# A change to a kernel

A Trainium2 kernel in raw Bass. Each change is traced through the code before it is run; then its result is given, and at the end why.

## The inputs

From the reference program:

~~~python
kernel_name = 'mk_seq_postln_d2_jaxref_r8_9afc93'
~~~

The reference program's inputs, by name, type and shape:

~~~text
L0_attn_hidden_states: float32 [4, 512, 256]
L0_attn_w_qkv: float32 [256, 768]
L0_attn_b_qkv: float32 [768]
L0_attn_w_out: float32 [256, 256]
L0_attn_b_out: float32 [256]
L0_ffn_amp_w: float32 [256, 256]
L0_ffn_amp_b: float32 [256]
L0_ffn_ph_w: float32 [256, 256]
L0_ffn_ph_b: float32 [256]
L0_ffn_ent_w: float32 [2, 256, 1024]
L0_ffn_ent_b: float32 [2, 1024]
L0_ffn_ent_pw: float32 [2, 1024, 256]
L0_ffn_ent_pb: float32 [2, 256]
L0_ffn_path_w: float32 [2, 2, 256, 256]
L0_ffn_path_b: float32 [2, 2, 256]
L0_ffn_phase: float32 [2, 2, 256]
L0_ffn_ln3_g: float32 [2, 256]
L0_ffn_ln3_b: float32 [2, 256]
L0_ffn_ln4_g: float32 [2, 256]
L0_ffn_ln4_b: float32 [2, 256]
L1_attn_cos: float32 [512, 16]
L1_attn_sin: float32 [512, 16]
L1_attn_Wq: float32 [256, 256]
L1_attn_Wk: float32 [256, 256]
L1_attn_Wv: float32 [256, 256]
L1_attn_Wo: float32 [256, 256]
L1_ffn_W1: float32 [6, 1024, 256]
L1_ffn_B1: float32 [6, 1024]
L1_ffn_W2: float32 [6, 256, 1024]
L1_ffn_B2: float32 [6, 256]
L1_ffn_LN_G: float32 [5, 256]
L1_ffn_LN_B: float32 [5, 256]
~~~

## The kernel

This version passes the check below. Parts that the changes do not touch are left out, as marked.

~~~python
from contextlib import ExitStack
import numpy as np
import concourse.bass as bass
from concourse import mybir
ALU = mybir.AluOpType
ACT = mybir.ActivationFunctionType
F32 = mybir.dt.float32
F32R = mybir.dt.float32r
I32 = mybir.dt.int32
P = 128
B, S, D = 4, 512, 256
RT = S // P
KC = D // P
NT = B * RT
H, DH = 16, 16
PAIRS = H // 2
SLOT = 64
# ... lines 18 to 111 left out
def sb(stack, nc, name, shape, dt=F32):
# ... lines 113 to 115 left out
def build(nc, A, out):
    g = Shared()
    top = ExitStack()
    with top:
        g.ps = top.enter_context(nc.psum_tensor("ps", [P, 8, 512], F32))
        g.ident = sb(top, nc, "ident", [P, P])
        g.ident_r = sb(top, nc, "ident_r", [P, P], F32R)
        g.xT_h = sb(top, nc, "xT_h", [P, B, KC, S], F32R)
        g.xT_l = sb(top, nc, "xT_l", [P, B, KC, S], F32R)
# ... lines 125 to 143 left out
        g.x3_dram = nc.dram_tensor("x3_kept", (B, S, D), F32, kind="Internal").ap()
# ... lines 145 to 167 left out
def prep(nc, A, g):
    ps, ident, pre = g.ps, g.ident, g.pre
    stack = ExitStack()
    with stack:
# ... lines 172 to 186 left out
        rows = bias_rows.shape[0]
# ... lines 188 to 263 left out
        def _(pe):
            for l in range(2):
# ... lines 266 to 274 left out
                if l == 0:
                    pe.wait_ge(s["small_in"], 96 + 16 * 2 * (STAGES - 1))
                    pe.transpose(ps[:, 0, 0:rows], bias_rows[:, :], ident[0:rows, 0:rows]).then_inc(s["p_bias"], 1)
# ... lines 278 to 292 left out
        def _(v):
# ... lines 294 to 300 left out
            before = phase
            for c in TWO_PI:
                chain.step(v.scalar_tensor_tensor(turn, sin_full, -c, before,
                                                  ALU.mult, ALU.add))
                chain.settle()
                before = turn
# ... lines 307 to 312 left out
            v.tensor_copy(g.bias_col[:, :], ps[:, 0, 0:rows]).then_inc(s["v_bias"], 1)
# ... lines 314 to 357 left out
                chain.settle()
                v.sem_inc(s["v_prod"], 1)
                v.wait_ge(s["a_split"], n + 1)
                if st == 0:
                    chain.step(v.tensor_tensor(g.stage_w_l[:, st, :, :], dst[:, :, :],
                                               g.stage_w_h[:, st, :, :].bitcast(F32), ALU.subtract))
                else:
                    for c in range(KC):
                        ins = v.scalar_tensor_tensor(g.stage_w_l[:, st, c, :], dst[:, c, :], row_gain(st, c),
                                                     g.stage_w_h[:, st, c, :].bitcast(F32), ALU.mult, ALU.subtract)
                    chain.step(ins)
            chain.settle()
            v.wait_ge(s["p_fold"], STAGES - 1)
            v.tensor_tensor(stage_c[:, 1:STAGES, :], stage_c[:, 1:STAGES, :], folded, ALU.add
                            ).then_inc(s["v_c"], 1)
            v.wait_ge(s["a_split"], STAGES + 1)
# ... lines 374 to 380 stand in the diff
           (4, 0, "stack", (2, 0)), (4, 1, "project", (2, 2)), (4, 2, "stack", (2, 1)),
           (5, 0, "project", (2, 3)), (5, 1, "stack", (2, 2)), (5, 3, "stack", (2, 3)),
           (6, 0, "project", (3, 0)), (6, 1, "project", (3, 1)), (6, 2, "next_T", 0),
           (7, 0, "project", (3, 2)), (7, 1, "next_T", 1), (7, 3, "project", (3, 3)))
HIGH_AT = {(0, 0): (1, 1), (0, 2): (1, 2), (1, 1): (1, 3), (3, 2): (2, 0), (4, 0): (2, 1), (4, 3): (2, 2),
           (5, 2): (2, 3), (7, 2): (3, 0)}
LOW_AT = {(0, 1): (1, 1), (0, 3): (1, 2), (1, 2): (1, 3), (3, 3): (2, 0), (4, 1): (2, 1), (5, 0): (2, 2),
          (5, 3): (2, 3), (7, 3): (3, 0)}
VALUES_AT = {(0, 3): ((1, 0), (1, 1)), (1, 0): ((1, 2),), (1, 1): ((1, 3),),
             (4, 3): ((2, 0), (2, 1)), (5, 0): ((2, 2),), (5, 2): ((2, 3),)}
PREVIOUS = ("att_T", "out", "next_T")
AFTER = [(kind, n) for kind in PREVIOUS for n in range(2)]
BEFORE = [("project", (2, 0)), ("project", (2, 1)), ("stack", (2, 0)), ("project", (2, 2)),
          ("stack", (2, 1)), ("project", (2, 3)), ("stack", (2, 2)), ("stack", (2, 3))]
def of_entry(when, half):
    return half == 1 or when != "last"
def work_table(when):
    table = {}
    for p, r, kind, arg in WORK_AT:
        if kind in PREVIOUS:
            used = when != "first"
        else:
            used = when != "last" if kind == "x_T" else of_entry(when, arg[0])
        if used:
            table[p, r] = (kind, arg)
    return table
def group_at(p, r, when):
    return r == RT - 1 and p % 2 == 0 and (p > 0 or when != "first")
def exchange_list(when):
    table, uses = work_table(when), []
# ... lines 411 to 418 stand in the diff
                uses.append(("group", p // 2 - 1))
    return uses
class Uses:
    def __init__(self, before, per_entry, after):
        self.before, self.after = before, after
        self.lists = {when: per_entry(when) for when in ("first", "loop", "last")}
    def number(self, i, when, key):
        if when == "before":
            return self.before.index(key) + 1
        if when == "first":
            return len(self.before) + self.lists["first"].index(key) + 1
        start = len(self.before) + len(self.lists["first"])
        if when == "after":
            return start + (B - 2) * len(self.lists["loop"]) + len(self.lists["last"]) + self.after.index(key) + 1
# ... lines 433 to 439 stand in the diff
    GROUPS = H // 4
    UH = H // 2
    UC = 3 * D // 2
    UP = UH // 2
    COLS = [S - P * i for i in range(RT)]
    OFF = [sum(COLS[:i]) for i in range(RT)]
# ... lines 446 to 452 stand in the diff
        wout_h = sb(stack, nc, "wout_h", [P, KC, D], F32R)
        wout_l = sb(stack, nc, "wout_l", [P, KC, D], F32R)
        q_mask = sb(stack, nc, "q_mask", [P, S])
        rope = sb(stack, nc, "rope", [P, 2, RT, 4])
        b_qkv = sb(stack, nc, "b_qkv", [P, 3 * D])
        b_out = sb(stack, nc, "b_out", [P, D])
        x_h = sb(stack, nc, "x_h", [P, KC, S], F32R)
        x_l = sb(stack, nc, "x_l", [P, KC, S], F32R)
        att_h = sb(stack, nc, "att_h", [P, KC, S], F32R)
        att_l = sb(stack, nc, "att_l", [P, KC, S], F32R)
        qkv = sb(stack, nc, "qkv", [P, RT, UC])
        turned = sb(stack, nc, "turned", [P, 2, 2 * UH * 4])
        q_stack = sb(stack, nc, "q_stack", [P, UH, SLOT], F32R)
        k_stack = sb(stack, nc, "k_stack", [P, UH, SLOT], F32R)
        qT = sb(stack, nc, "qT", [P, PAIRS, S], F32R)
        kT = sb(stack, nc, "kT", [P, PAIRS, S], F32R)
        val = sb(stack, nc, "val", [P, RT, H, 2 * DH])
        out_T = sb(stack, nc, "out_T", [P, S])
        neg_max = sb(stack, nc, "neg_max", [P, P], F32R)
        top_score = sb(stack, nc, "top_score", [P, 2, 2 * RT])
        neg_rows = sb(stack, nc, "neg_rows", [2 * RT, 2, P], F32R)
        probs = sb(stack, nc, "probs", [P, 2, 2, sum(COLS)])
        inv = sb(stack, nc, "inv", [P, RT, 4])
        att = sb(stack, nc, "att", [P, RT, D])
        flat = probs[:, :, :, :].rearrange("p a b c -> p (a b c)")
        raw_qkv = flat[:, 0:KC * 3 * D].rearrange("p (c n) -> p c n", c=KC)
        raw_out = flat[:, KC * 3 * D:KC * 4 * D].rearrange("p (c n) -> p c n", c=KC)
        x_dram = A["L0_attn_hidden_states"].rearrange("b (t p) d -> p b t d", p=P)
        work, outputs, exchange = ps[:, 5, :], ps[:, 6, :], ps[:, 7, :]
        block = stack.enter_context(nc.Block())
        def tile_number(i, half, t):
            return RT * (2 * i + half) + t
        def entries(eng, entry):
            entry(0, "first")
# ... lines 487 to 492 stand in the diff
            if not isinstance(count, int) or count > 0:
                eng.wait_ge(sem, count)
        @block.sync
        def _(sp):
            sp.dma_start(x_in, x_dram[:, 0, :, :]).then_inc(s["x_in"], 16)
            sp.dma_start(ident[:, :], A["c_ident"]).then_inc(s["const_in"], 16)
            sp.dma_start(q_mask[:, :], A["c_qmask"]).then_inc(s["const_in"], 16)
            sp.dma_start(rope[:, :, :, :], A["c_rope"]).then_inc(s["const_in"], 16)
            sp.dma_start(b_qkv[:, :], A["L0_attn_b_qkv"].unsqueeze(0).broadcast_to([P, 3 * D])
                         ).then_inc(s["const_in"], 16)
            sp.dma_start(b_out[:, :], A["L0_attn_b_out"].unsqueeze(0).broadcast_to([P, D])
                         ).then_inc(s["const_in"], 16)
            sp.dma_start(x_res, x_dram[:, 0, :, :]).then_inc(s["xres_in"], 16)
            sp.dma_start(g.w2_raw[:, :, :], A["L0_ffn_ent_w_T"][0].rearrange("(c p) n -> p c n", p=P)
                         ).then_inc(g.pre["w2_in"], 16)
# ... lines 508 to 514 stand in the diff
                    sp.dma_start(qT[row:row + 1, p, :].bitcast(F32).rearrange("o (t c) -> o t c", t=RT),
                                 neg_rows[o * RT:(o + 1) * RT, p % 2, :].bitcast(F32)
                                 ).then_inc(s[f"m_row{p % 2}"], 16)
            def entry(i, when):
                if when != "last":
                    sp.wait_ge(s["v_xT"], i + 1)
                    sp.dma_start(x_in, x_dram[:, i + 1, :, :]).then_inc(s["x_in"], 16)
                for p in range(PAIRS):
                    if p < PAIRS - 1 or when != "last":
                        max_row(i, when, p + 1)
# ... lines 525 to 531 stand in the diff
            pool.memset(val[:, :, :, DH:2 * DH], 1.0).then_inc(s["g_ones"], 1)
            pool.wait_ge(s["const_in"], 80)
            chain = Chain(pool, s["g_chain"])
            def heads_of(t):
                return qkv[:, t, :].rearrange("p (h c d) -> p h c d", h=UH, c=3)
            def rotate(i, when, half, t):
                n = tile_number(i, half, t)
                pool.wait_ge(s["work_read"], WORK.number(i, when, ("project", (half, t))) + 1)
                wait(pool, s["g_rope"], n)
                r = heads_of(t)[:, :, 0:2, 0:4]
                by_cos = turned[:, 0, :].rearrange("p (h c d) -> p h c d", h=UH, c=2)
                by_sin = turned[:, 1, :].rearrange("p (h c d) -> p h c d", h=UH, c=2)
                def table(w, lo, hi):
                    return rope[:, w, t, lo:hi].unsqueeze(1).unsqueeze(1).broadcast_to([P, UH, 2, hi - lo])
                chain.step(pool.tensor_tensor(by_cos, r, table(0, 0, 4), ALU.mult))
                chain.step(pool.tensor_tensor(by_sin[:, :, :, 0:2], r[:, :, :, 2:4], table(1, 0, 2), ALU.mult))
                chain.step(pool.tensor_tensor(by_sin[:, :, :, 2:4], r[:, :, :, 0:2], table(1, 2, 4), ALU.mult))
                chain.settle()
                pool.tensor_tensor(r, by_cos, by_sin, ALU.add).then_inc(s["g_rope"], 1)
            def values(half, t):
                u = half % 2
                pool.tensor_copy(val[:, t, u * UH:(u + 1) * UH, 0:DH], heads_of(t)[:, :, 2, :]
                                 ).then_inc(s["g_val"], 1)
            def select(i, p, r):
                pool.wait_ge(s["a_exp"], 2 * ((i * PAIRS + p) * RT + r + 1))
# ... lines 557 to 560 left out
            def stack_low(i, half, t):
                pool.wait_ge(s["a_stack"], tile_number(i, half, t) + 1)
# ... lines 563 to 565 left out
                pool.tensor_tensor(k_stack[:, :, 2 * DH:3 * DH], heads[:, :, 1, :],
                                k_stack[:, :, 0:DH].bitcast(F32), ALU.subtract).then_inc(s["g_stack"], 1)
# ... lines 568 to 575 left out
            def entry(i, when):
# ... lines 577 to 579 left out
                for p in range(PAIRS):
                    for r in range(RT):
# ... lines 582 to 587 left out
                        for half, t in VALUES_AT.get((p, r), ()):
                            if of_entry(when, half):
                                if t == 0:
                                    wait(pool, s["p_out"], i * GROUPS + (half - 1) * GROUPS // 2)
                                    pool.sem_inc(g.carrier["g_carrier"], 1)
                                values(half, t)
                        if when != "first" and (p, r) == (PAIRS - 1, 0):
                            keep(i - 1)
                        if when != "first" and (p, r) == (PAIRS - 1, 2):
# ... lines 597 to 599 left out
            for t in range(RT):
                rotate(-1, "before", 2, t)
                values(2, t)
                stack_low(-1, 2, t)
            for t in range(RT):
                rotate(-1, "before", 3, t)
# ... lines 606 to 610 left out
        def _(act):
# ... lines 612 to 616 left out
            act.activation(wqkv_h[:, :, :], raw_qkv, ACT.Copy).then_inc(s["wsplit_h"], 1)
# ... lines 618 to 620 left out
            def high(i, when, kind, arg):
                act.wait_ge(s["p_work"], WORK.number(i, when, (kind, arg)))
                if kind == "x_T":
                    act.activation(x_h[:, arg, :], work, ACT.Copy).then_inc(s["a_xT"], 1)
                elif kind == "att_T":
                    act.activation(att_h[:, arg, :], work, ACT.Copy).then_inc(s["a_attT"], 1)
                else:
                    act.sem_inc(g.carrier["a_carrier"], 1)
                    act.activation(g.xT_h[:, i - 1, arg, :], work, ACT.Copy).then_inc(s["a_nT"], 1)
            def stack_high(i, half, t):
                act.wait_ge(s["g_rope"], tile_number(i, half, t) + 1)
# ... lines 632 to 634 left out
                act.activation(k_stack[:, :, :].rearrange("p h (n d) -> p h n d", d=DH)[:, :, 0:2, :],
                               bcast(heads[:, :, 1, :], 2, [P, UH, 2, DH]), ACT.Copy).then_inc(s["a_stack"], 1)
            def copy_k(i, when, half, t):
                u = half % 2
                act.wait_ge(s["p_work"], WORK.number(i, when, ("stack", (half, t))))
                act.activation(kT[:, u * UP:(u + 1) * UP, t * P:(t + 1) * P],
                               work.rearrange("p (b c) -> p b c", c=P), ACT.Copy).then_inc(s["work_read"], 1)
            def copy_q(i, when, half, t):
                u = half % 2
                act.wait_ge(s["p_ex"], EXCHANGE.number(i, when, ("stack", (half, t))))
                act.activation(qT[:, u * UP:(u + 1) * UP, t * P:(t + 1) * P],
                               exchange.rearrange("p (b c) -> p b c", c=P), ACT.Copy).then_inc(s["ex_read"], 1)
            def exponentials(i, p, r):
                j = J_ORDER[r]
                for o in range(2):
                    act.wait_ge(s["p_score"], ((i * PAIRS + p) * RT + r) * 2 + o + 1)
                    act.activation(probs[:, p % 2, o, OFF[j]:OFF[j] + COLS[j]],
                                   ps[:, score_bank(r, o), 0:COLS[j]], ACT.Exp).then_inc(s["a_exp"], 1)
            def copy_outputs(i, when, q, use):
                act.wait_ge(s["p_out"], i * GROUPS + q + 1)
                act.wait_ge(s["p_ex"], EXCHANGE.number(i, when, use))
                act.activation(out_T[:, :], outputs, ACT.Copy).then_inc(s["a_out"], 1)
            def entry(i, when):
                table = work_table(when)
                for p in range(PAIRS):
# ... lines 660 to 666 stand in the diff
                            copy_q(i, when, *arg)
                        elif kind in ("x_T", "att_T", "next_T"):
                            high(i, when, kind, arg)
                        if (p, r) in HIGH_AT and of_entry(when, HIGH_AT[p, r][0]):
                            stack_high(i, *HIGH_AT[p, r])
            for c in range(KC):
                high(-1, "before", "x_T", c)
            for t in range(RT):
                stack_high(-1, 2, t)
                copy_k(-1, "before", 2, t)
                copy_q(-1, "before", 2, t)
            stack_high(-1, 3, 0)
            entries(act, entry)
            copy_outputs(B - 1, "last", GROUPS - 1, ("group", GROUPS - 2))
            for kind in ("att_T", "next_T"):
                for c in range(KC):
                    high(B, "after", kind, c)
        @block.tensor
        def _(pe):
            pe.wait_ge(s["const_in"], 80)
            def max_pass(i, p, t, unit_at):
                if p % UP == 0:
                    key = ("stack", (1 if p else 2, t))
                    pe.wait_ge(s["work_read"], WORK.number(*unit_at, key) + 1)
                    pe.wait_ge(s["ex_read"], EXCHANGE.number(*unit_at, key) + 1)
# ... lines 692 to 699 stand in the diff
                if r == 0:
                    pe.wait_ge(s[f"m_row{p % 2}"], 32 * (i * (PAIRS // 2) + p // 2 + 1))
                wait(pe, s["a_exp"], ((i * PAIRS + p) * RT + r) * 2 - (0 if r == 0 else 1))
                for o in range(2):
                    rows = slice(o * SLOT, (o + 1) * SLOT)
                    pe.matmul(ps[:, score_bank(r, o), 0:COLS[j]], kT[rows, p, j * P:(j + 1) * P],
                              qT[rows, p, j * P:S], start=True, stop=True).then_inc(s["p_score"], 1)
            def value_pass(i, q, r):
                j = J_ORDER[r]
                if r == 0:
                    pe.wait_ge(s["a_out"], i * GROUPS + q + 1)
                    if q % 2 == 0:
                        pe.wait_ge(s["g_val"], 2 * RT * i + (q // 2 + 1) * RT)
                pe.wait_ge(s["g_sel"], (i * PAIRS + 2 * q + 1) * RT + r + 1)
                for h in range(4):
                    rows = 2 * DH * h
                    mm = pe.matmul(outputs[rows:rows + 2 * DH, j * P:S], val[:, j, 4 * q + h, :],
                                   probs[:, h // 2, h % 2, OFF[j]:OFF[j] + COLS[j]],
                                   start=(r == 0), stop=(r == RT - 1))
                if r == RT - 1:
# ... lines 720 to 727 stand in the diff
                for t in range(RT):
                    mm = pe.transpose(exchange[:, t * P:(t + 1) * P], out_T[:, t * P:(t + 1) * P], ident[:, :])
                mm.then_inc(s["p_ex"], 1)
            def use_work(i, when, kind, arg):
                pe.wait_ge(s["work_read"], WORK.number(i, when, (kind, arg)))
                if kind == "project":
                    half, t = arg
                    u, n = half % 2, 0
                    for c in range(KC):
                        for x, w in ((x_h, wqkv_h), (x_h, wqkv_l), (x_l, wqkv_h)):
                            mm = pe.matmul(work[:, 0:UC], x[:, c, t * P:(t + 1) * P],
                                           w[:, c, u * UC:(u + 1) * UC], start=(n == 0), stop=(n == 5))
                            n += 1
                elif kind == "stack":
                    pe.wait_ge(s["g_stack"], tile_number(i, *arg) + 1)
                    for p in range(UP):
                        mm = pe.transpose(work[:, p * P:(p + 1) * P].bitcast(F32R),
                                          k_stack[:, 2 * p:2 * p + 2, :].rearrange("p a b -> p (a b)"), ident_r[:, :])
# ... lines 746 to 753 left out
                else:
                    if kind == "x_T":
                        pe.wait_ge(s["x_in"], 16 * (i + 2))
                        src = x_in
                    elif kind == "att_T":
                        pe.wait_ge(s["ex_read"], EXCHANGE.number(i, when, ("group", -1)) + 1)
# ... lines 760 to 764 left out
                        mm = pe.transpose(work[:, t * P:(t + 1) * P], src[:, t, arg * P:(arg + 1) * P], ident[:, :])
                mm.then_inc(s["p_work"], 1)
                if kind == "stack":
                    pe.wait_ge(s["ex_read"], EXCHANGE.number(i, when, (kind, arg)))
                    for p in range(UP):
                        mm = pe.transpose(exchange[:, p * P:(p + 1) * P].bitcast(F32R),
                                          q_stack[:, 2 * p:2 * p + 2, :].rearrange("p a b -> p (a b)"), ident_r[:, :])
                    mm.then_inc(s["p_ex"], 1)
            def entry(i, when):
                table = work_table(when)
                for p in range(PAIRS):
                    for r in range(RT):
                        if p + 2 < PAIRS:
                            max_pass(i, p + 2, r, (i, when))
                        elif when != "last":
                            max_pass(i + 1, p + 2 - PAIRS, r, (i, when))
                        if r == 1 and (p < PAIRS - 1 or when != "last"):
                            max_rows(i, when, p + 1, i * PAIRS + p + 1)
                        score_pass(i, p, r)
                        if p % 2 and r >= 2:
                            value_pass(i, p // 2, r - 2)
                        elif p % 2 == 0 and r < 2 and p:
                            value_pass(i, p // 2 - 1, r + 2)
                        elif p == 0 and r < 2 and when != "first":
                            value_pass(i - 1, GROUPS - 1, r + 2)
                        if (p, r) in table:
                            use_work(i, when, *table[p, r])
                        if group_at(p, r, when):
                            transpose_outputs(i, when, p // 2 - 1)
            use_work(-1, "before", "x_T", 0)
            use_work(-1, "before", "x_T", 1)
            pe.wait_ge(s["wsplit_l"], 2)
            pe.wait_ge(s["const_v"], 1)
            pe.wait_ge(s["g_ones"], 1)
            for kind, arg in BEFORE:
                use_work(-1, "before", kind, arg)
            for p in range(2):
                for t in range(RT):
                    max_pass(0, p, t, (-1, "before"))
                    if p == 0:
                        use_work(-1, "before", "project", (3, t))
                    if p and t == 1:
                        max_rows(-1, "before", 0, 0)
            entries(pe, entry)
            for r in range(2, RT):
                value_pass(B - 1, GROUPS - 1, r)
            transpose_outputs(B - 1, "after", GROUPS - 1)
# ... lines 812 to 814 left out
        def _(v):
            chain = Chain(v, s["v_chain"])
            for name in ("work_read", "ex_read", "a_out", "v_norm", "g_x1"):
                v.sem_inc(s[name], 1)
            v.sem_inc(s["v_max"], 2)
            v.sem_inc(s["v_neg"], 2)
            v.wait_ge(s["const_in"], 80)
            v.tensor_copy(ident_r[:, :], ident[:, :]).then_inc(s["const_v"], 1)
            v.memset(neg_max[:, :].bitcast(F32), 0.0)
            v.memset(q_stack[:, :, 3 * DH:SLOT].bitcast(F32), 0.0)
            chain.step(v.memset(k_stack[:, :, 3 * DH:SLOT].bitcast(F32), 0.0))
            chain.settle()
            v.memset(k_stack[:, :, 3 * DH:3 * DH + 1].bitcast(F32), 1.0).then_inc(s["mask_v"], 1)
            def maximum(i, p, t):
                if t == 0:
                    v.wait_ge(s["v_neg"], i * PAIRS + p + 1)
                for o in range(2):
# ... lines 832 to 848 stand in the diff
                chain.step(v.reciprocal(inv[:, :, :], o[:, :, :, DH]))
                chain.settle()
                q = q % GROUPS
                v.tensor_tensor(
                    att[:, :, 4 * q * DH:4 * (q + 1) * DH].rearrange("p t (h d) -> p t h d", h=4),
                    o[:, :, :, 0:DH], bcast(inv[:, :, :], 3, [P, RT, 4, DH]), ALU.mult).then_inc(s["ex_read"], 1)
            def low(i, when, kind, c):
                b = i + 1 if kind == "x_T" else i - 1
                v.wait_ge(s[{"x_T": "a_xT", "att_T": "a_attT", "next_T": "a_nT"}[kind]], KC * b + c + 1)
                if kind == "x_T":
                    high, dst = x_h[:, c, :], x_l[:, c, :]
                elif kind == "att_T":
                    high, dst = att_h[:, c, :], att_l[:, c, :]
                else:
                    high, dst = g.xT_h[:, b, c, :], g.xT_l[:, b, c, :]
                v.tensor_tensor(dst, work, high.bitcast(F32), ALU.subtract).then_inc(s["work_read"], 1)
                if kind == "x_T" and c == KC - 1:
                    v.sem_inc(s["v_xT"], 1)
            def take_work(i, when, kind, arg):
                v.wait_ge(s["p_work"], WORK.number(i, when, (kind, arg)))
                if kind == "project":
                    half, t = arg
                    u, n = half % 2, tile_number(i, half, t)
                    wait(v, s["g_stack"], n - RT + 1)
                    wait(v, s["g_val"], n - RT + 1)
                    v.tensor_tensor(qkv[:, t, :], work[:, 0:UC], b_qkv[:, u * UC:(u + 1) * UC], ALU.add
                                    ).then_inc(s["work_read"], 1)
                else:
                    v.wait_ge(s["g_res"], i)
                    v.wait_ge(s["v_norm"], i)
                    v.tensor_tensor(g.rsum[:, 2 * arg:2 * arg + 2, :], work.rearrange("p (b c) -> p b c", c=D),
                                    x_res[:, 2 * arg:2 * arg + 2, :], ALU.add).then_inc(s["work_read"], 1)
            def normalise(i, when):
                v.wait_ge(s["work_read"], WORK.number(i, when, ("out", 1)) + 1)
                yield from layernorm_steps(v, chain, g.lnw, g.rsum, xn[:, 0, :, :], s["v_norm"],
                                           (s["g_x1"], i))
            def entry(i, when):
                table = work_table(when)
                slots = [(p, r) for p in range(PAIRS) for r in range(RT)]
                norm = iter(())
                steps = GROUPS + RSTD_STEPS
                if when == "loop":
                    chain.enter(i - 1, steps)
                for n, (p, r) in enumerate(slots):
                    if p + 2 < PAIRS:
                        maximum(i, p + 2, r)
                    elif when != "last":
# ... lines 896 to 902 stand in the diff
                    kind, arg = table.get((p, r), (None, None))
                    if kind in ("project", "out"):
                        take_work(i, when, kind, arg)
                    if group_at(p, r, when):
                        take_outputs(i, when, p // 2 - 1)
                    if r == RT - 1:
                        if p + 2 < PAIRS:
                            negate(i, p + 2)
                        elif when != "last":
                            negate(i + 1, p + 2 - PAIRS)
                    if (p, r) == (4, 0) and when != "first":
                        norm = normalise(i, when)
                    next(norm, None)
                    next(norm, None)
                assert next(norm, None) is None
                if when == "loop":
                    chain.leave(B - 2)
            for c in range(KC):
                low(-1, "before", "x_T", c)
            v.wait_ge(s["wsplit_h"], 1)
            v.tensor_tensor(wqkv_l[:, :, :], raw_qkv, wqkv_h[:, :, :].bitcast(F32),
                            ALU.subtract).then_inc(s["wsplit_l"], 1)
            v.wait_ge(s["wsplit_h"], 2)
            v.tensor_tensor(wout_l[:, :, :], raw_out, wout_h[:, :, :].bitcast(F32),
                            ALU.subtract).then_inc(s["wsplit_l"], 1)
            for kind, arg in BEFORE:
                if kind == "project":
                    take_work(-1, "before", kind, arg)
            for p in range(2):
                for t in range(RT):
                    maximum(0, p, t)
# ... lines 934 to 940 stand in the diff
            for c in range(KC):
                low(B, "after", "att_T", c)
            for half in range(2):
                take_work(B, "after", "out", half)
            for _ in normalise(B, "after"):
                pass
            for c in range(KC):
                low(B, "after", "next_T", c)
            chain.settle()
def wave_ffn(nc, A, g):
    ps, ident, xn, hs = g.ps, g.ident, g.xn, g.hs
    LAST = STAGES - 1
    stack = ExitStack()
    with stack:
        s = sems(stack, nc, "p_gate a_gate a_trig v_h a_hh g_xl g_xa p_lin v_scale a_norm g_mul p_T a_th v_tl "
                 "v_chain v_res v_scale2 a_norm2")
        amp = sb(stack, nc, "amp", [P, B, KC, S])
        tanh = sb(stack, nc, "tanh", [P, B, KC, S])
        scale = sb(stack, nc, "scale", [P, B, RT])
        shift = sb(stack, nc, "shift", [P, B, RT])
        half = g.x_b[:, :, :].rearrange("p (b n) d -> p b (n d)", b=B).rearrange("p b (c s) -> p b c s", c=KC)
# ... lines 962 to 976 left out
        def _(pe):
            for b in range(B):
                for w in range(2):
                    for m in range(KC):
# ... lines 981 to 984 left out
                        for c in range(KC):
                            cols = slice(w * D + m * P, w * D + (m + 1) * P)
# ... lines 987 to 1075 left out
        def _(pool):
            pool.wait_ge(g.pre["rows_in"], 16 * 5)
            for b in range(B):
                rows = slice(b * RT, (b + 1) * RT)
                pool.tensor_tensor(g.x_a[:, rows, :], g.x_a[:, rows, :], bcast(g.last_b[:, :], 1, [P, RT, D]), ALU.add
# ... lines 1081 to 1140 left out
def attention1(nc, A, g):
    ps, ident, hs = g.ps, g.ident, g.hs
    UNITS = KC + RT
    NUM = P + P // DH
    stack = ExitStack()
    with stack:
# ... lines 1147 to 1149 left out
        q = sb(stack, nc, "q", [P, 2, KC, S])
        k = sb(stack, nc, "k", [P, 2, RT, D])
        v1 = sb(stack, nc, "v1", [P, 2, RT, KC, P + 1])
        ex = sb(stack, nc, "ex", [P, 2, S])
        pos = sb(stack, nc, "pos", [P, 2, S])
# ... lines 1155 to 1157 left out
        att_h = sb(stack, nc, "att1_h", [P, KC, S], F32R)
        att_l = sb(stack, nc, "att1_l", [P, KC, S], F32R)
# ... lines 1160 to 1177 left out
        def _(pe):
            pe.wait_ge(s["g_ones"], 1)
            def unit(b, j):
# ... lines 1181 to 1186 left out
                for c in range(KC):
                    if j < KC:
                        cols = slice(j * P, (j + 1) * P)
                        parts = ((g.wq_h[:, c, cols], g.xT_h[:, b, c, :]), (g.wq_h[:, c, cols], g.xT_l[:, b, c, :]),
                                 (g.wq_l[:, c, cols], g.xT_h[:, b, c, :]))
                    else:
                        cols = slice((j - KC) * P, (j - KC + 1) * P)
# ... lines 1194 to 1260 left out
        def _(act):
            for step in range(B + 2):
# ... lines 1263 to 1269 left out
                if step < B:
                    b = step
                    for j in range(UNITS):
                        n = b * UNITS + j
                        width = S if j < KC else D
# ... lines 1275 to 1296 left out
        def _(v):
            chain = Chain(v, s["v_chain"])
            v.wait_ge(s["blocks_in"], 16)
            def unit(b, j):
                n = b * UNITS + j
                width = S if j < KC else D
# ... lines 1303 to 1386 left out
def ffn1(nc, A, g, out):
    ps, ident, xn, hs = g.ps, g.ident, g.xn, g.hs
    LAST = BLOCKS - 1
    HB = B * FC
    stack = ExitStack()
    with stack:
        s = sems(stack, nc, "p_T a_T v_T a_w v_w p_hid a_g v_gl p_out v_sum v_chain v_norm g_chain g_mul g_res g_bb "
# ... lines 1394 to 1398 left out
        G_h = sb(stack, nc, "G_h", [P, 2, FC, S], F32R)
        G_l = sb(stack, nc, "G_l", [P, 2, FC, S], F32R)
        G32 = sb(stack, nc, "G32", [P, 4, S])
# ... lines 1402 to 1439 left out
        def _(pool):
            pool.tensor_tensor(g.mlp_b[:, :, :], g.mlp_b[:, :, :], g.mlp_b2[:, 1:BLOCKS, :], ALU.add
                               ).then_inc(s["g_bb"], 1)
            chain = Chain(pool, s["g_chain"])
# ... lines 1444 to 1447 left out
            with pool.Fori(0, LAST) as i:
                for b in range(B):
                    rows = slice(b * RT, (b + 1) * RT)
                    pool.wait_ge(s["v_norm"], turn_of(i, b))
                    pool.sem_inc(g.carrier["g_carrier"], 1)
                    pool.tensor_tensor(g.x_a[:, rows, :], xn[:, b % 2, :, :],
# ... lines 1454 to 1456 left out
                    pool.tensor_tensor(g.x_a[:, rows, :], g.x_a[:, rows, :],
                                       bcast(g.mlp_b[:, i, :], 1, [P, RT, D]), ALU.add).then_inc(s["g_res"], 1)
        @block.tensor
        def _(pe):
# ... lines 1461 to 1506 left out
            def turn(i, when):
# ... lines 1508 to 1517 left out
                if when != "last":
                    transposes(i, 0)
                output(i, 2)
                if when != "last":
# ... lines 1522 to 1525 left out
            turn(LAST, "last")
            output(LAST, 3)
        @block.scalar
        def _(act):
# ... lines 1530 to 1564 left out
            def turn(i, when):
# ... lines 1566 to 1578 left out
                for f in range(FC):
                    gelu(i, 3, f)
                    if f % 2 and when != "last":
                        weight_high(i, 4 + f // 2)
                if when != "last":
# ... lines 1584 to 1587 left out
            turn(LAST, "last")
        @block.vector
        def _(v):
# ... lines 1591 to 1618 left out
            def norm(i, b, last):
                v.wait_ge(s["v_sum"], turn_of(i, b))
                if last:
# ... lines 1622 to 1631 left out
                if last and b >= 2:
# ... lines 1633 to 1650 left out
            def turn(i, when):
                last = when == "last"
# ... lines 1653 to 1663 left out
                gelu_lows(i, 2, norm(i, 0, last))
                low(i - 1 if when != "first" else None, 3)
                residual(i, 1)
                gelu_lows(i, 3, norm(i, 1, last), [] if last else [(2 * k + 1, 4 + k) for k in range(4)])
                if not last:
# ... lines 1669 to 1676 left out
            turn(LAST, "last")
# ... lines 1678 to 1691 left out
def shape_constants():
    q = np.arange(P)
    kmask = np.where(q[:, None] > q[None, :], np.float32(MASKED), np.float32(0))
    qmask = np.zeros((P, S), np.float32)
    qmask[:, S - P:] = kmask.T
    inv_freq = (np.float32(1.0) / np.float32(10000.0) ** (np.arange(0, 4, 2, dtype=np.float32) / np.float32(4)))
    angle = np.arange(S, dtype=np.float32)[:, None] * inv_freq[None, :].astype(np.float32)
# ... lines 1699 to 1706 left out
def kernel(**inputs):
# ... lines 1708 to 1713 left out
    out = nc.dram_tensor("out", (B, S, D), F32, kind="ExternalOutput").ap()
# ... lines 1715 to 1717 left out
~~~

## The check

Each version is built for the chip and then run in the instruction-level simulator with its race detector on. The run must end, and the outputs must be finite and agree with the reference within bounds. A version can fail by a data race, a semaphore race, a deadlock, NaN or inf, wrong values, a read of memory that it has not written, or a refusal by the build. The simulator fills memory that was never written with NaN and refuses most reads of bytes that still belong to an earlier tile. The race detector takes semaphore waits and drains, with what follows from them, as order. Queue order serves between TensorE's matmuls and transposes, except in the row-tile case below; on another engine it does not order a compute instruction's write after an earlier compute instruction's read, whatever the distance. It also counts as data races, when nothing orders them, two engines on one PSUM bank and 32-partition quadrant, reads included; two matmuls from different row tiles of one tiling mode into one bank and quadrant; and two Pool instructions in which different Q7 cores both read or both write the same 16 partitions, the cores being counted from each operand's start partition. A wait on an engine's compute instruction covers its earlier compute instructions. Most reads of SBUF or PSUM bytes last written under another tensor's name are refused, padding included.

## Change 1, to the kernel above

~~~diff
--- before.py
+++ after.py
@@ -374,7 +374,7 @@
             v.tensor_tensor(g.stage_c_l[:, :, :], stage_c[:, :, :], g.stage_c_h[:, :, :].bitcast(F32),
                             ALU.subtract).then_inc(s["v_l"], 1)
 J_ORDER = (0, 3, 1, 2)
-WORK_AT = ((0, 0, "stack", (1, 0)), (0, 2, "stack", (1, 1)), (0, 3, "x_T", 0),
+WORK_AT = ((0, 0, "stack", (1, 0)), (0, 1, "x_T", 0), (0, 2, "stack", (1, 1)),
            (1, 0, "stack", (1, 2)), (1, 1, "x_T", 1), (1, 3, "stack", (1, 3)),
            (2, 0, "att_T", 0), (2, 1, "project", (2, 0)), (2, 2, "att_T", 1),
            (3, 0, "out", 0), (3, 1, "project", (2, 1)), (3, 3, "out", 1),
@@ -411,8 +411,6 @@
     for p in range(PAIRS):
         for r in range(RT):
             kind, arg = table.get((p, r), (None, None))
-            if r == 1 and (p < PAIRS - 1 or when != "last"):
-                uses.append(("neg", p + 1))
             if kind == "stack":
                 uses.append((kind, arg))
             if group_at(p, r, when):
@@ -433,7 +431,7 @@
         return (i - 1) * len(self.lists["loop"]) + start + self.lists[when].index(key) + 1
 WORK = Uses([("x_T", 0), ("x_T", 1)] + BEFORE + [("project", (3, t)) for t in range(RT)],
             lambda when: list(work_table(when).values()), AFTER)
-EXCHANGE = Uses([("stack", (2, t)) for t in range(RT)] + [("neg", 0)], exchange_list, [("group", -1)])
+EXCHANGE = Uses([("stack", (2, t)) for t in range(RT)], exchange_list, [("group", -1)])
 def attention0(nc, A, g):
     ps, ident, ident_r, xn = g.ps, g.ident, g.ident_r, g.xn
     x_in, x_res = g.hs[:, 0, :, :], g.hs[:, 1, :, :]
@@ -446,7 +444,7 @@
     stack = ExitStack()
     with stack:
         s = sems(stack, nc, "const_in qkv_in out_in wsplit_h wsplit_l const_v mask_v x_in xres_in g_res g_ones "
-                 "p_work work_read p_ex ex_read a_xT a_attT a_nT v_xT g_rope g_chain g_val a_stack g_stack "
+                 "p_work work_read p_ex ex_read p_rows v_rows a_xT a_attT a_nT v_xT g_rope g_chain g_val a_stack g_stack "
                  "p_max v_max v_neg m_row0 m_row1 p_score a_exp g_sel p_out a_out v_chain v_norm g_x1")
         wqkv_h = sb(stack, nc, "wqkv_h", [P, KC, 3 * D], F32R)
         wqkv_l = sb(stack, nc, "wqkv_l", [P, KC, 3 * D], F32R)
@@ -487,6 +485,8 @@
             with eng.Fori(1, B - 1) as i:
                 entry(i, "loop")
             entry(B - 1, "last")
+        def max_at(t):
+            return slice(2 * P, 3 * P) if t == 0 else slice(0, (t + 1) * P)
         def score_bank(r, o):
             return 2 + (2 * r + o) % 3
         def wait(eng, sem, count):
@@ -508,7 +508,7 @@
             sp.dma_start(g.w1_raw[:, :, :].rearrange("p c (m d) -> p (c m) d", d=D),
                            A["L0_ffn_ent_pw"][0].rearrange("(c p) n -> p c n", p=P)).then_inc(g.pre["w1_in"], 16)
             def max_row(i, when, pair):
-                sp.wait_ge(s["ex_read"], EXCHANGE.number(i, when, ("neg", pair)) + 1)
+                sp.wait_ge(s["v_rows"], i * PAIRS + pair + 1)
                 p = pair % PAIRS
                 for o in range(2):
                     row = o * SLOT + 3 * DH
@@ -525,7 +525,7 @@
                     if p == 4 and when != "first":
                         sp.wait_ge(s["work_read"], WORK.number(i, when, ("out", 1)) + 1)
                         sp.dma_start(x_res, x_dram[:, i, :, :]).then_inc(s["xres_in"], 16)
-            max_row(-1, "before", 0)
+            max_row(0, "before", 0)
             entries(sp, entry)
         @block.gpsimd
         def _(pool):
@@ -660,7 +660,7 @@
                     for r in range(RT):
                         exponentials(i, p, r)
                         if r == 2 and p % 2 == 0 and (p or when != "first"):
-                            copy_outputs(i, when, p // 2 - 1, ("neg", p + 1))
+                            copy_outputs(i, when, p // 2 - 1, (("stack", (1, 0)), ("stack", (1, 3)), ("group", 0), ("group", 1))[p // 2])
                         kind, arg = table.get((p, r), (None, None))
                         if kind == "stack":
                             copy_k(i, when, *arg)
@@ -692,8 +692,10 @@
                 for o in range(2):
                     n = (i * PAIRS + p) * 2 * RT + 2 * t + o
                     rows = slice(o * SLOT, (o + 1) * SLOT)
-                    pe.wait_ge(s["v_max"], n + 1)
-                    pe.matmul(ps[:, o, 0:(t + 1) * P], qT[rows, p, t * P:(t + 1) * P],
+                    pe.wait_ge(s["v_max"], n + 1 - (2 if t == 1 else 0))
+                    if t == RT - 1 and o == 0:
+                        wait(pe, s["v_rows"], i * PAIRS + p)
+                    pe.matmul(ps[:, o, max_at(t)], qT[rows, p, t * P:(t + 1) * P],
                               kT[rows, p, 0:(t + 1) * P], start=True, stop=True).then_inc(s["p_max"], 1)
             def score_pass(i, p, r):
                 j = J_ORDER[r]
@@ -720,8 +722,8 @@
                     mm.then_inc(s["p_out"], 1)
             def max_rows(i, when, p, pair):
                 pe.wait_ge(s["v_neg"], pair + 3)
-                pe.wait_ge(s["ex_read"], EXCHANGE.number(i, when, ("neg", p)))
-                pe.transpose(exchange[:, 0:P].bitcast(F32R), neg_max[:, :], ident_r[:, :]).then_inc(s["p_ex"], 1)
+                wait(pe, s["v_rows"], pair)
+                pe.transpose(ps[:, 0, S - P:S].bitcast(F32R), neg_max[:, :], ident_r[:, :]).then_inc(s["p_rows"], 1)
             def transpose_outputs(i, when, q):
                 pe.wait_ge(s["a_out"], i * GROUPS + q + 2)
                 pe.wait_ge(s["ex_read"], EXCHANGE.number(i, when, ("group", q if when != "after" else -1)))
@@ -832,17 +834,18 @@
                     v.wait_ge(s["p_max"], (i * PAIRS + p) * 2 * RT + 2 * t + o + 1)
                     v.sem_inc(g.carrier["v_carrier"], 1)
                     v.tensor_tensor_reduce(
-                        ps[:, o, 0:(t + 1) * P], ps[:, o, 0:(t + 1) * P], q_mask[:, S - (t + 1) * P:S],
+                        ps[:, o, max_at(t)], ps[:, o, max_at(t)], q_mask[:, S - (t + 1) * P:S],
                         1.0, MASKED, ALU.add, ALU.max,
                         top_score[:, p % 2, o * RT + t:o * RT + t + 1]).then_inc(s["v_max"], 1)
             def negate(i, p):
                 v.wait_ge(s["v_max"], (i * PAIRS + p + 1) * 2 * RT + 2)
                 v.tensor_scalar(neg_max[:, 0:2 * RT], top_score[:, p % 2, :], -1.0, None,
                                 ALU.mult).then_inc(s["v_neg"], 1)
-            def take_rows(i, when, key, pair, half):
-                v.wait_ge(s["p_ex"], EXCHANGE.number(i, when, ("neg", key)))
+            def take_rows(i, key):
+                pair, half = key % 2, i * (PAIRS // 2) + key // 2
+                v.wait_ge(s["p_rows"], i * PAIRS + key + 1)
                 wait(v, s[f"m_row{pair}"], 32 * half)
-                v.tensor_copy(neg_rows[:, pair, :], ps[0:2 * RT, 7, 0:P]).then_inc(s["ex_read"], 1)
+                v.tensor_copy(neg_rows[:, pair, :], ps[0:2 * RT, 0, S - P:S]).then_inc(s["v_rows"], 1)
             def take_outputs(i, when, q):
                 v.wait_ge(s["p_ex"], EXCHANGE.number(i, when, ("group", q if when != "after" else -1)))
                 o = exchange.rearrange("p (t h d) -> p t h d", t=RT, h=4)
@@ -896,7 +899,7 @@
                         maximum(i + 1, p + 2 - PAIRS, r)
                     if r == 1 and (p < PAIRS - 1 or when != "last"):
                         q = p + 1
-                        take_rows(i, when, q, q % 2, i * (PAIRS // 2) + q // 2)
+                        take_rows(i, q)
                     kind, arg = table.get(slots[n - 1], (None, None)) if n else (None, None)
                     if kind in ("x_T", "att_T", "next_T"):
                         low(i, when, kind, arg)
@@ -934,7 +937,7 @@
                     if p == 0:
                         take_work(-1, "before", "project", (3, t))
                     if p and t == 1:
-                        take_rows(-1, "before", 0, 0, 0)
+                        take_rows(0, 0)
                 negate(0, p)
             entries(v, entry)
             take_outputs(B - 1, "after", GROUPS - 1)
~~~

### Trace

1. The diff, hunk by hunk.
 - `WORK_AT`: `x_T 0` moves from slot (0,3) to (0,1), touching bank 5 order and `x_h`.
 - `exchange_list` and `EXCHANGE`: the `neg` uses leave bank 7.
 - `sems`: new `p_rows` and `v_rows`.
 - `max_at`: columns 256:384 for t=0, 0:(t+1)*128 otherwise, in banks 0 and 1.
 - `max_row` on SP: waits `v_rows`; the first call becomes `max_row(0, "before", 0)`.
 - `copy_outputs`: its `use` key becomes a stack or group key.
 - `max_pass`: the `v_max` wait is 2 lower for t=1, a `v_rows` wait is added for t=3 and o=0, and the output slice changes.
 - `max_rows`: transposes into `ps[:, 0, S - P:S]` and increments `p_rows`.
 - `maximum` and `take_rows`: new slices; `take_rows` reads bank 0 and increments `v_rows`; call sites follow.

2. The `x_T 0` move. Tables are built in `WORK_AT` order, and (0,0), (0,1), (0,2) is slot order. PE issues it in slot (0,1), ACT runs `high` there, and VectorE runs `low` one slot later, through `slots[n - 1]`. The stack at (0,2) waits for `work_read` from that `low`. VectorE reaches it after `maximum` t=2, whose matmuls PE issues at the start of (0,2), before the stack. No circular wait appears.

3. The bank 7 list. Is any `neg` key still looked up? The lookups in `max_row`, `max_rows`, `take_rows` and `copy_outputs` are all replaced. `p_ex` and `ex_read` lose one increment per pair on both sides, and `EXCHANGE` loses one entry per pair. Stacks (2,t) are numbers 1 to 4 and the first entry begins at 5. The counts agree.

4. The `copy_outputs` keys. Before `out_T` is overwritten, the preceding group's transposes must be done. For p=2 that group is -1 at slot (0,3), and `("stack", (1, 3))` at (1,3) comes later on PE. For p=4, group 0 at (2,3) is named itself; for p=6, group 1 at (4,3) is. For p=0, the preceding group 2 stood at (6,3) of the previous entry, and stack (1,0) follows it. Half 1 exists in every entry, and `group_at` holds at (2,3) and (4,3) in every entry, so every key exists. This closes.

5. `v_rows` counts. `take_rows(0, 0)` waits `p_rows >= 1` and raises `v_rows` to 1. SP waits `0*8+0+1 = 1`. In the loop, key p+1 gives `i*8+p+2`, on both the VectorE and SP sides. `max_rows` for pair k waits `v_rows >= k`, which pairs 0 to k-1 provide. `max_pass` for pair 1, t=3, waits `v_rows >= 1`, delivered after t=1 of that pair. For pair 8 (i=1, p=0) it waits 8, and pair 7 was taken at (6,1). No deadlock here.

6. The lowered `v_max` wait: `pe.wait_ge(s["v_max"], n + 1 - (2 if t == 1 else 0))`. `v_max` starts at 2, so `n + 1` means reductions 0 to n-2 are complete, the last of them on the same bank. Lowered, it means only 0 to n-4. For the first t=1, o=0 matmul: n = 2, and the wait is for 1, already met by the initial 2. The reduction of t=0, o=0 (index 0, bank 0) need not have run.
 The two use disjoint columns: the reduction reads and writes 256:384, the matmul writes 0:256. Does that suffice? The matmul has 128 stationary columns, so it writes all four quadrants of bank 0; the reduction touches all 128 partitions of bank 0. The Trainium skill's PSUM page says that collisions go by bank and quadrant, that disjoint columns of one bank still collide, and that a guard must cover the bank rather than the address.

7. Does any other wait order index 0 before that matmul? The prologue on PE is `max_pass(0, 0, 0)`, then `use_work(-1, "before", "project", (3, 0))`, then `max_pass(0, 0, 1)`.
 - `project (3,0)` is work number 2 + 8 + 1 = 11. It waits `work_read >= 11`: the initial 1 plus two `x_T` and eight `BEFORE` reads. VectorE's shares of these all precede `maximum(0, 0, 0)` in its program; the others are ACT's `copy_k`.
 - `max_pass(0, 0, 1)` waits on stack (2,1): `work_read` for an earlier use, and `ex_read >= 3`, raised by ACT's `copy_q`.
 - The read of project (3,0) comes after `maximum(0, 0, 0)` on VectorE, but PE first waits for it at project (3,1), after the t=1 matmuls.
 So PE waits on no VectorE instruction at or after the first reduction. VectorE's own `p_max >= 1` orders it after matmul 0 only. The matmul for t=1, o=0 and the reduction for t=0, o=0 are unordered on one bank. The same holds for bank 1: n = 3 waits for 2, also already met.

8. The row transpose, `pe.transpose(ps[:, 0, S - P:S]...)`. In the prologue it is issued after `max_pass(0, 1, 1)`. It waits `v_neg >= 3`, which `negate(0, 0)` reaches at the end of pair 0. VectorE then does `maximum(0, 1, 0)` and `maximum(0, 1, 1)` on banks 0 and 1 with nothing making PE wait for them. The transpose into bank 0 can meet the t=1, o=0 reduction: a second collision. In the loop `max_rows` for pair p+1 needs `negate` of that pair, issued at the end of slot row p-1, so the gap repeats.

9. The row read, `v.tensor_copy(neg_rows[:, pair, :], ps[0:2 * RT, 0, S - P:S])`. The next PE write of bank 0 is `max_pass` t=2, o=0, which waits `v_max >= n + 1`, covering the t=1, o=0 reduction. `take_rows` follows both t=1 reductions, so it is not covered; the `v_rows` wait stands only at t=3. Partitions 0 to 7 lie in quadrant 0, which the matmul writes: a third collision. The t=3 wait protects the shared bytes 384:512, but not the bank.

10. Data in other respects. t=0 reads `q_mask[:, 384:512]`, 128 wide, matching 256:384. t=2 writes 0:384 over t=0's columns only after index n-2, later than t=0. The transpose output stays in F32R through the bitcast as before, and the copy of 8 rows is legal for VectorE reading PSUM. Every byte read from bank 0 is written under the name `ps`. No build refusal shows.

11. Forecast. Values, counts and waits are consistent, so a deadlock or wrong slice is not expected. The first fault is the t=1 matmul of pair 0 beside the t=0 reduction in bank 0, with no order between two engines. Since the missing order is in the program, it does not depend on timing. The transpose and the row read add two more of the same kind. A data race on a PSUM bank is forecast.

Verdict before the run: it fails with a data race (chance of passing: 3 in 100).

### Result

The version failed with a data race.

~~~text
PsumBankConflict: PSUM bank conflict (core 0): DVE READ(ps) and the earlier PE WRITE(ps) both use PSUM bank 0, partitions 0-31, and nothing orders them: the earlier instruction is PE instruction #73 and engine DVE is only synchronized with PE instructions through #65.
Prior Instruction I-2142 :  PE Matmult wait:S[v_max]>=1 out=[dt.float32@ps_set:[[4096, 128], [1, 256]]] in=[dt.float32r@kT_set:[[4096, 64], [1, 256]], dt.float32r@qT_set+128:[[4096, 64], [1, 128]]] start_tensor_calc=True stop_tensor_calc=True tile_size=(64, 128) tile_position=(0, 0)  update:S[p_max]++1
Current Instruction I-4346 : DVE TENSOR_TENSOR_REDUCE_ADD_MAX out=[dt.float32@ps_set+256:[[4096, 128], [1, 128]], dt.float32@top_score_set:[[16, 128], [1, 1]]] in=[dt.float32@ps_set+256:[[4096, 128], [1, 128]], dt.float32@q_mask_set+384:[[512, 128], [1, 128]], -1000000000000000000000000000000, 1] isa_opcode=174 verify=True op_name=TENSOR_TENSOR_REDUCE_ADD_MAX rd1_en=True subdim=0 shape=CustomDveShape.TTSS imm2=0.0 row=1 perf_max=0 stateful=False 
~~~

## Trying a fix

Steps 6 and 7 found this: I-2142 waits only `v_max>=1` and writes bank 0 beside reduction I-4346; VectorE knows PE only through #65, not #73. Restore `n + 1`. Steps 8 and 9 name the same slip at the row transpose and row read, mended by waits there.

~~~diff
--- before.py
+++ after.py
@@ -693,6 +693,6 @@
                     n = (i * PAIRS + p) * 2 * RT + 2 * t + o
                     rows = slice(o * SLOT, (o + 1) * SLOT)
-                    pe.wait_ge(s["v_max"], n + 1 - (2 if t == 1 else 0))
-                    if t == RT - 1 and o == 0:
+                    pe.wait_ge(s["v_max"], n + 1)
+                    if t == 2 and o == 0:
                         wait(pe, s["v_rows"], i * PAIRS + p)
                     pe.matmul(ps[:, o, max_at(t)], qT[rows, p, t * P:(t + 1) * P],
@@ -724,4 +724,6 @@
                 pe.wait_ge(s["v_neg"], pair + 3)
                 wait(pe, s["v_rows"], pair)
+                if when != "last" or p < PAIRS - 1:
+                    pe.wait_ge(s["v_max"], (pair + 1) * 2 * RT + 5)
                 pe.transpose(ps[:, 0, S - P:S].bitcast(F32R), neg_max[:, :], ident_r[:, :]).then_inc(s["p_rows"], 1)
             def transpose_outputs(i, when, q):
~~~

Every bank 0 hand-over now has an order: the t=1 matmul follows the t=0 reduction, the transpose follows the t=1 reduction, and the t=2 matmul follows the row read. The count 8 * (pair + 1) + 5 covers index 8 * (pair + 1) + 2. The final pair has no successor, so the wait is skipped and `v_neg` covers it. The main risk is a deadlock or a hidden race around the moved `x_T`; none shows in the printed order. Chance of passing: 86 in 100.

The patched version passed the check.

The pass confirms the three orders together: restored `n + 1`, the transpose's `v_max` wait and the `v_rows` wait moved to t=2. No run tested one alone, and the patched version was not run on a chip. It cures the fault by supplying the missing order. It gives up the overlap that the lowered t=1 wait sought, so `max_at` no longer serves that overlap; the rows stay out of bank 7.

## Why change 1 failed

The deciding rule goes by bank and quadrant, not by column. It comes from the check's text and the Trainium skill's PSUM page. Before the change, `n + 1` put each matmul after the previous reduction in its bank, and the row transpose and its read used `exchange`, bank 7, under `ex_read` and `p_ex`.

A chip would be harmed whenever the two overlap: the skill page measures the collision at disjoint columns, with wrong reads, mostly dropped VectorE writes and an error status. No chip run is shown.

The trace in hindsight. The forecast was right. Step 6 decided it, and it holds. Step 7's search for another order is borne out by "through #65". The first result settles that doubt only. The collisions of steps 8 and 9, the row transpose and the row read in bank 0, were not shown by a run, as the checker stopped earlier; their counts hold (reductions 0 to 7 covered before the first transpose, 0 to 10 before the t=2, o=0 matmul of pair 1). The patched version keeps both in bank 0 and orders them by waits on `v_max` and `v_rows`. Its pass agrees with steps 2 to 5, which found no deadlock in the `x_T` move, the shorter bank 7 list, the new keys and the `v_rows` counts.

To carry over. When a change loosens a semaphore wait between two engines because their PSUM columns have become disjoint, check whether the two accesses still share a bank and a 32-partition quadrant, and count the wait from the semaphore's initial value.
